# A change to a kernel

A Trainium2 kernel in Tile for eight cores. Each change is traced through the code before it is run; then its result is given, and at the end why.

## The inputs

From the reference program:

~~~python
kernel_name = 'mk_sandwich_d1_jaxref_r8_c51f67'
~~~

The reference program's inputs, by name, type and shape, before any split over the cores:

~~~text
L0_attn_hidden_states: bfloat16 [1, 1024, 256]
L0_attn_q_a_w: bfloat16 [192, 256]
L0_attn_q_a_ln_w: bfloat16 [192]
L0_attn_q_b_w: bfloat16 [3072, 192]
L0_attn_kv_a_w: bfloat16 [1088, 256]
L0_attn_kv_a_ln_w: bfloat16 [64]
L0_attn_kv_b_w: bfloat16 [4096, 64]
L0_attn_o_w: bfloat16 [256, 2048]
L0_attn_sp_q_w: bfloat16 [256, 256]
L0_attn_sp_k_w: bfloat16 [256, 256]
L0_attn_sp_v_w: bfloat16 [256, 256]
L0_attn_sp_o_w: bfloat16 [256, 256]
L0_attn_gate_w: bfloat16 [2, 256]
L0_attn_gate_b: bfloat16 [2]
L0_ffn_up_kernel: bfloat16 [256, 1024]
L0_ffn_up_bias: bfloat16 [1024]
L0_ffn_down_kernel: bfloat16 [1024, 256]
L0_ffn_down_bias: bfloat16 [256]
~~~

## The kernel

This version passes the check below.

~~~python
import numpy as np
import ml_dtypes
from concourse import bass, mybir
BF = mybir.dt.bfloat16
F32 = mybir.dt.float32
I32 = mybir.dt.int32
ACT = mybir.ActivationFunctionType
OP = mybir.AluOpType
AX = mybir.AxisListType
ROWS = ("core_a", "core_b", "hbm")
GROUPS = [list(range(8))]
SC_MAIN = 192.0 ** -0.5
SC_PAT = 0.25
L_MIN, L_MAX = 1e-25, 1e25
def input_shard_spec():
    return {
        "L0_attn_hidden_states": (None, ROWS, None),
        "L0_attn_q_b_w": (ROWS, None),
        "L0_attn_kv_b_w": (ROWS, None),
        "L0_attn_o_w": (None, ROWS),
        "L0_attn_sp_q_w": (ROWS, None),
        "L0_attn_sp_k_w": (ROWS, None),
        "L0_attn_sp_v_w": (ROWS, None),
        "L0_ffn_up_kernel": (None, ROWS),
        "L0_ffn_down_kernel": (ROWS, None),
    }
def _rope_tables():
    inv = 1.0 / 10000.0 ** (np.arange(0, 64, 2, dtype=np.float32) / 64)
    ang = np.outer(inv, np.arange(1024, dtype=np.float32)).astype(np.float32)
    ang = np.tile(ang, (4, 1)).reshape(128, 2, 512)
    sign = np.where(np.arange(128) % 64 < 32, -1.0, 1.0)[:, None, None]
    return np.stack([np.cos(ang), sign * np.sin(ang)], 2).astype(ml_dtypes.bfloat16)
def kernel(tc, ins, outs):
    nc = tc.nc
    rope_d = nc.inline_tensor(_rope_tables(), name="rope_tab")
    pid = nc.sync.partition_id()
    with (
        tc.sbuf_pool(name="sb", bufs=1) as sb,
        tc.sbuf_pool(name="pp", bufs=8) as pp,
        tc.sbuf_pool(name="fb", bufs=2) as fb,
        tc.psum_pool(name="ps", bufs=3) as ps,
        tc.psum_pool(name="pb", bufs=1) as pb,
        tc.psum_pool(name="pa", bufs=1) as pa,
        tc.manual_schedule(),
    ):
        _body(tc, nc, ins, outs[0], rope_d, pid, sb, pp, fb, ps, pb, pa)
def _body(tc, nc, ins, out_d, rope_d, pid, sb, pp, fb, ps, pb, pa):
    def s_tile(shape=(128, 2, 512), dt=F32):
        return ps.tile(list(shape), dt, name="s", tag="s")
    def a_tile(shape, dt):
        return pa.tile(shape, dt, name="a", tag="a")
    def b_tile(shape=(128, 512), dt=F32):
        return pb.tile(list(shape), dt, name="b", tag="b")
    def T(shape, dt, name):
        return sb.tile(shape, dt, name=name)
    qa = ins["L0_attn_q_a_w"]
    kva = ins["L0_attn_kv_a_w"]
    qb = ins["L0_attn_q_b_w"]
    x = T([128, 256], BF, "x")
    w1 = T([128, 256], BF, "w1")
    w2 = T([128, 256], BF, "w2")
    w3 = T([128, 256], BF, "w3")
    w4 = T([128, 256], BF, "w4")
    qbn = T([128, 2, 192], BF, "qbn")
    qbp = T([128, 192], BF, "qbp")
    kvb = T([128, 4, 64], BF, "kvb")
    lnq = T([128, 2], BF, "lnq")
    lnk = T([128, 1], BF, "lnk")
    gb = T([128, 2], BF, "gb")
    rope = T([128, 2, 2, 512], BF, "rope")
    wq = T([128, 512], BF, "wq")
    ow = T([128, 2, 256], BF, "ow")
    spo = T([128, 2, 256], BF, "spo")
    ubias = T([1, 1024], BF, "ubias")
    dbias = T([1, 256], BF, "dbias")
    qln = ins["L0_attn_q_a_ln_w"]
    nc.scalar.preload_act_table_set("abs_reciprocal_sqrt_and_small")
    nc.sync.dma_start(out=x[:], in_=ins["L0_attn_hidden_states"][0, :, :])
    nc.scalar.dma_start(out=w3[34:66, :], in_=ins["L0_attn_sp_q_w"][:, :])
    nc.sync.dma_start(out=w1[:], in_=qa[0:128, :])
    nc.sync.dma_start(out=w2[0:64, :], in_=qa[128:192, :])
    nc.scalar.dma_start(out=w3[66:98, :], in_=ins["L0_attn_sp_k_w"][:, :])
    nc.scalar.dma_start(out=qbn[:], in_=qb[:, :].rearrange("(h r) c -> r h c", h=2)[0:128])
    for hh in range(2):
        nc.sync.dma_start(out=qbp[64 * hh:64 * hh + 64, :], in_=qb[192 * hh + 128:192 * hh + 192, :])
    nc.sync.dma_start(out=gb[:], in_=ins["L0_attn_gate_b"][:].unsqueeze(0).broadcast_to([128, 2]))
    nc.sync.dma_start(out=lnq[:, 0:1], in_=qln[0:128].unsqueeze(1))
    nc.sync.dma_start(out=lnq[0:64, 1:2], in_=qln[128:192].unsqueeze(1))
    kln = ins["L0_attn_kv_a_ln_w"]
    nc.sync.dma_start(out=w4[:], in_=kva[bass.ds(pid * 128 + 64, 128), :])
    nc.sync.dma_start(out=lnk[0:64, :], in_=kln[:].unsqueeze(1))
    nc.sync.dma_start(out=lnk[64:128, :], in_=kln[:].unsqueeze(1))
    nc.sync.dma_start(out=rope[:], in_=rope_d[:, :, :, :])
    idt = T([128, 128], BF, "idt")
    ident = idt[:]
    nc.gpsimd.memset(ident, 0.0)
    nc.gpsimd.affine_select(out=ident, in_=ident, compare_op=OP.not_equal, fill=1.0, base=0,
                            pattern=[[-1, 128]], channel_multiplier=1)
    nc.gpsimd.dma_start(out=w2[64:128, :], in_=kva[0:64, :])
    nc.gpsimd.dma_start(out=w3[2:34, :], in_=ins["L0_attn_sp_v_w"][:, :])
    nc.gpsimd.dma_start(out=w3[0:2, :], in_=ins["L0_attn_gate_w"][:, :])
    nc.gpsimd.dma_start(out=kvb[:], in_=ins["L0_attn_kv_b_w"][:, :].rearrange("(g d) c -> d g c", g=4))
    zt = T([128, 512], BF, "zt")
    nc.vector.memset(zt[:], 0.0)
    def warm(t, k, n=256):
        for _ in range(k):
            nc.tensor.matmul(t, lhsT=zt[:, 0:128], rhs=zt[:, 0:n], start=True, stop=True, skip_group_check=True)
    ones = T([1, 128], BF, "ones")
    eps5 = T([128, 1], F32, "eps5")
    eps6 = T([128, 1], F32, "eps6")
    vown = T([128, 72], BF, "vown")
    PQ = T([128, 1024], BF, "PQ")
    PK = T([128, 1024], BF, "PK")
    wTp = T([128, 2, 256], BF, "wTp")
    pv = T([128, 8, 2, 17], BF, "pv")
    nc.vector.memset(eps5[:], 1e-5)
    nc.vector.memset(eps6[:], 1e-6)
    nc.vector.memset(ones[:], 1.0)
    nc.vector.memset(wTp[:], 0.0)
    wl = T([128, 2, 256], BF, "wl")
    nc.vector.memset(wl[64:128, 1, :], 0.0)
    nc.vector.memset(pv[:, :, :, 16:17], 1.0)
    onesb = T([128, 1], BF, "onesb")
    nc.vector.memset(onesb[:], 1.0)
    nc.vector.memset(vown[:, 64:72], 0.0)
    nc.vector.memset(vown[:, 64:66], 1.0)
    hT_all = T([128, 8, 2, 128], BF, "hT_all")
    hqT_all = T([128, 8, 2, 128], BF, "hqT_all")
    V = T([128, 8, 72], BF, "V")
    K0 = T([128, 8, 128], BF, "K0")
    K1 = T([128, 8, 128], BF, "K1")
    wovd = T([128, 8, 2, 256], BF, "wovd")
    upq_all = T([128, 8, 2, 128], BF, "upq_all")
    dnq_all = T([128, 8, 256], BF, "dnq_all")
    rc0 = T([128, 8, 64], BF, "rc0")
    rc1 = T([128, 8, 64], BF, "rc1")
    rcp = T([128, 8, 32], BF, "rcp")
    fl_all = T([128, 8, 16], BF, "fl_all")
    res_all = T([128, 8, 256], BF, "res_all")
    cc_ctx = tc.collective(replica_groups=GROUPS, shared_outs=[hT_all[:], hqT_all[:], V[:], K0[64:128], K1[0:64],
                           wovd[:], upq_all[:], dnq_all[:], rc0[:], rc1[:], rcp[:], res_all[:], fl_all[:]], sems=14)
    with cc_ctx as cc:
        sems = list(cc.sems)
        def send(dst, src, pat, sem, rearr=False):
            kw = {"rearrange" if rearr else "repeat": pat}
            return cc.remote_dma_broadcast_einops(dst, src, remote_sem=sem, **kw)
        def stats(src, name):
            st = T([128, 6], F32, name + "st")
            mv = T([128, 2], F32, name + "mv")
            rs = T([128, 1], F32, name + "rs")
            nc.vector.bn_stats(out=st[:], in_=src)
            nc.vector.bn_aggr(out=mv[:], in_=st[:])
            nc.scalar.activation(out=rs[:], in_=mv[:, 1:2], func=ACT.Abs_reciprocal_sqrt, bias=eps5[:])
            nc.scalar.preload_act_table_set("natural_log_exp_and_others")
            return mv, rs
        mv, rs = stats(x[:], "l0")
        h = T([128, 256], BF, "h")
        for c in range(2):
            cs = slice(128 * c, 128 * c + 128)
            nc.vector.tensor_scalar(out=h[:, cs], in0=x[:, cs], scalar1=mv[:, 0:1], scalar2=rs[:], op0=OP.subtract, op1=OP.mult)
        wT = T([128, 2, 354], BF, "wT")
        tw = b_tile((128, 2, 512), BF)
        dz = s_tile()
        m1 = s_tile()
        warm(dz[:, 0, :], 6, 512)
        for c in range(2):
            nc.tensor.transpose(tw[:, c, 0:128], w1[:, 128 * c:128 * c + 128], ident)
        hT = T([128, 2, 128], BF, "hT")
        ht_ps = a_tile([128, 128], BF)
        nc.tensor.transpose(ht_ps[:], h[:, 0:128], ident)
        nc.tensor.matmul(dz[:, 1, 0:128], lhsT=h[:, 128:256], rhs=ident, start=True, stop=True)
        nc.vector.tensor_copy(hT[:, 0, :], ht_ps[:])
        nc.vector.tensor_copy(hT[:, 1, :], dz[:, 1, 0:128])
        tw3 = a_tile([128, 2, 98], BF)
        for c in range(2):
            nc.tensor.transpose(tw3[:, c, :], w3[0:98, 128 * c:128 * c + 128], ident[0:98, 0:98])
        for c in range(2):
            nc.tensor.transpose(tw[:, c, 128:256], w2[:, 128 * c:128 * c + 128], ident)
        i0 = [send(hT_all[:, :, c, :], hT[:, c, :], "R p n -> S p R n", sems[12 * c]) for c in range(2)]
        nc.scalar.copy(wT[:, :, 256:290], tw3[:, :, 0:34])
        wv = wTp[:].rearrange("p c (k r h d) -> p c k r h d", k=2, r=2, h=2)
        for k in range(2):
            for r in range(2):
                nc.scalar.copy(wv[:, :, k, r, :, 0:16], tw3[:, :, 34 + 32 * k:66 + 32 * k].rearrange("p c (h d) -> p c h d", h=2))
        nc.vector.tensor_copy(wT[:, :, 0:256], tw[:, :, 0:256])
        nat = a_tile([128, 512], F32)
        warm(dz[:, 0, :], 1, 512)
        warm(dz[:, 0, 0:256], 1)
        for c in range(2):
            nc.tensor.matmul(nat[:, 0:258], lhsT=hT[:, c, :], rhs=wT[:, c, 0:258], start=(c == 0), stop=(c == 1))
        for c, n in ((0, 128), (1, 64)):
            cs = slice(128 * c, 128 * c + n)
            for col, wd, l, r in ((0, 64, qbp[:, cs], ident[:, 0:64]), (64, 64, qbn[:, 0, cs], kvb[:, 0, :]),
                                  (128, 64, qbn[:, 1, cs], kvb[:, 2, :]), (192, 64, qbp[:, cs], ident[:, 64:128])):
                nc.tensor.matmul(m1[0:n, c, col:col + wd], lhsT=l, rhs=r, start=(col == 0), stop=True, skip_group_check=True)
        mw = T([128, 2, 256], BF, "mw")
        nc.vector.memset(mw[64:128, 1, :], 0.0)
        nc.vector.tensor_copy(mw[:, 0, :], m1[:, 0, 0:256])
        nc.vector.tensor_copy(mw[0:64, 1, :], m1[0:64, 1, 0:256])
        ss = T([128, 2], F32, "ss")
        junk = T([128, 192], BF, "junk")
        rr = T([128, 2], F32, "rr")
        gt = T([128, 6], F32, "gt")
        nc.scalar.activation(out=junk[:], in_=nat[:, 0:192], func=ACT.Square, scale=192.0 ** -0.5, accum_out=ss[:, 0:1])
        nc.scalar.activation(out=junk[:, 0:64], in_=nat[:, 192:256], func=ACT.Square, scale=0.125, accum_out=ss[:, 1:2])
        nc.scalar.activation(out=rr[:], in_=ss[:], func=ACT.Ln, bias=eps6[:])
        nc.scalar.activation(out=rr[:], in_=rr[:], func=ACT.Exp, scale=-0.5)
        nc.vector.tensor_tensor(out=gt[:, 0:2], in0=nat[:, 256:258], in1=gb[:], op=OP.add)
        nc.vector.tensor_tensor(out=gt[:, 2:3], in0=gt[:, 1:2], in1=gt[:, 0:1], op=OP.subtract)
        nc.vector.tensor_tensor(out=gt[:, 3:4], in0=gt[:, 0:1], in1=gt[:, 1:2], op=OP.subtract)
        def proj(dst, wtile, cols, src, g):
            for c in range(2):
                nc.tensor.matmul(dst, lhsT=wtile[:, c, cols], rhs=src[:, 4 * g:4 * g + 4, c, :], start=(c == 0), stop=(c == 1))
        def half(g):
            return slice(512 * g, 512 * g + 512)
        pqt = s_tile()[:, 0, :]
        pkt = s_tile()[:, 0, :]
        for c in range(2):
            cc.wait_inc(sems[12 * c], i0[c], acquire=[hT_all[:, :, c, :]])
            for q, t in enumerate((pqt, pkt)):
                nc.tensor.matmul(t, lhsT=wTp[:, c, 128 * q:128 * q + 128], rhs=hT_all[:, 0:4, c, :], start=(c == 0), stop=(c == 1))
        nc.scalar.copy(PQ[:, half(0)], pqt)
        nc.scalar.activation(out=gt[:, 2:4], in_=gt[:, 2:4], func=ACT.Exp)
        hq = T([128, 256], BF, "hq")
        hqT = T([128, 2, 128], BF, "hqT")
        cT = T([128, 128], BF, "cT")
        cdup = T([128, 2, 64], BF, "cdup")
        nc.vector.tensor_copy(PK[:, 0:256], pkt[:, 0:256])
        nc.vector.tensor_copy(PK[:, 256:512], pkt[:, 256:512])
        nc.vector.tensor_scalar(out=hq[:], in0=h[:], scalar1=rr[:, 0:1], scalar2=None, op0=OP.mult)
        nc.vector.tensor_scalar(out=cdup[:], in0=nat[:, 192:256].unsqueeze(1).broadcast_to([128, 2, 64]), scalar1=rr[:, 1:2],
                                scalar2=None, op0=OP.mult)
        wk = T([128, 2, 128], BF, "wk")
        Wq = T([128, 2, 256], BF, "Wq")
        nc.gpsimd.tensor_tensor(out=wl[:, 0, :], in0=w1[:], in1=lnq[:, 0:1].broadcast_to([128, 256]), op=OP.mult)
        nc.gpsimd.tensor_tensor(out=wl[0:64, 1, :], in0=w2[0:64, :], in1=lnq[0:64, 1:2].broadcast_to([64, 256]), op=OP.mult)
        Q0 = T([128, 1024], BF, "Q0")
        Q1 = T([128, 1024], BF, "Q1")
        owT = T([128, 2, 256], BF, "owT")
        spoT = T([128, 2, 256], BF, "spoT")
        G = T([128, 8, 2], F32, "G")
        ctx = T([128, 2, 8, 64], BF, "ctx")
        ctp = T([128, 8, 32], BF, "ctp")
        RA = {}
        def bg_wk():
            wkt = a_tile([128, 2, 128], BF)
            for c in range(2):
                nc.tensor.transpose(wkt[:, c, :], w4[:, 128 * c:128 * c + 128], ident)
            nc.vector.tensor_copy(wk[:], wkt[:])
        def bg_hq():
            hqct = a_tile([128, 3, 128], BF)
            for c in range(2):
                nc.tensor.transpose(hqct[:, c, :], hq[:, 128 * c:128 * c + 128], ident)
            nc.tensor.transpose(hqct[:, 2, :], cdup[:].rearrange("p a b -> p (a b)"), ident)
            nc.vector.tensor_copy(hqT[:], hqct[:, 0:2, :])
            RA["i1"] = send(hqT_all[:], hqT[:], "R p c n -> S p R c n", sems[1])
            nc.vector.tensor_scalar(out=cT[:], in0=hqct[:, 2, :], scalar1=lnk[:], scalar2=None, op0=OP.mult)
            i = send(K0[64:128], cT[64:128, :], "R p n -> S p R n", sems[1])
            i += send(K1[0:64], cT[0:64, :], "R p n -> S p R n", sems[1])
            RA["i1"] += i
        def bg_pk1():
            t = s_tile()
            proj(t[:, 0, :], wTp, slice(128, 256), hT_all, 1)
            RA["pk1"] = t
        def ev_pk1():
            nc.vector.tensor_copy(PK[:, half(1)], RA["pk1"][:, 0, :])
        def bg_m2():
            m2 = b_tile((128, 2, 256), F32)
            for f in range(2):
                for c in range(2):
                    nc.tensor.matmul(m2[:, f, :], lhsT=wl[:, c, 128 * f:128 * f + 128], rhs=mw[:, c, :], start=(f == 0 and c == 0),
                                     stop=(c == 1), skip_group_check=True)
            RA["m2"] = m2
        def ev_m2():
            nc.vector.tensor_copy(Wq[:], RA["m2"][:])
        def bg_pq1():
            t = b_tile()
            proj(t[:], wTp, slice(0, 128), hT_all, 1)
            nc.vector.tensor_copy(PQ[:, half(1)], t[:])
        def bg_pv():
            pvt = a_tile([128, 8, 2, 16], F32)
            for r in range(8):
                for c in range(2):
                    nc.tensor.matmul(pvt[:, r], lhsT=hT_all[:, r, c, :], rhs=wT[:, c, 258:290], start=(r == 0 and c == 0),
                                     stop=(c == 1), skip_group_check=True)
            nc.vector.tensor_copy(pv[:, :, :, 0:16], pvt[:])
        def rot_load(dst, src, p0, n):
            for a in range(p0, p0 + n, 64):
                nc.sync.dma_start(out=dst[a:a + 32, :], in_=src[a + 32:a + 64, :])
                (nc.gpsimd if n > 64 else nc.sync).dma_start(out=dst[a + 32:a + 64, :], in_=src[a:a + 32, :])
        def bg_k(g):
            t = b_tile()
            proj(t[:], wk, slice(0, 128), hT_all, g)
            ra, rb = RA["k", g] = T([128, 512], BF, f"rak{g}"), T([128, 512], BF, f"rbk{g}")
            nc.vector.tensor_copy(ra[:], t[:])
            rot_load(rb, ra, 0, 128)
        def fin_k(g, part):
            ra, rb = RA["k", g]
            if part == 0:
                nc.gpsimd.tensor_tensor(out=ra[:], in0=ra[:], in1=rope[:, g, 0, :], op=OP.mult)
                nc.gpsimd.tensor_tensor(out=rb[:], in0=rb[:], in1=rope[:, g, 1, :], op=OP.mult)
                return
            for b, K in enumerate((K0, K1)):
                rs_ = slice(64 * b, 64 * b + 64)
                nc.vector.tensor_tensor(out=K[rs_, 4 * g:4 * g + 4, :].rearrange("p a b -> p (a b)"), in0=ra[rs_, :], in1=rb[rs_, :],
                                        op=OP.add)
        QB = (Q0, Q1)
        def bg_q(g, j):
            t = b_tile()
            proj(t[:], Wq, slice(128 * j, 128 * j + 128), hqT_all, g)
            if j == 0:
                RA["q", g] = T([128, 512], BF, f"rbq{g}")
            nc.vector.tensor_copy(QB[j][:, half(g)], t[:])
            rot_load(RA["q", g], QB[j][:, half(g)], 64 * j, 64)
        def fin_q(g, part):
            rb = RA["q", g]
            eng = nc.gpsimd if part else nc.vector
            Q = QB[part]
            rs_ = slice(64 * part, 64 * part + 64)
            eng.tensor_tensor(out=rb[rs_, :], in0=rb[rs_, :], in1=rope[rs_, g, 1, :], op=OP.mult)
            eng.tensor_tensor(out=Q[rs_, half(g)], in0=Q[rs_, half(g)], in1=rope[rs_, g, 0, :], op=OP.mult)
            eng.tensor_tensor(out=Q[rs_, half(g)], in0=Q[rs_, half(g)], in1=rb[rs_, :], op=OP.add)
        def bg_gate0():
            nc.vector.tensor_copy(vown[:, 0:64], cdup[:, 0, :])
        xc = T([128, 256], F32, "xc")
        vxe = T([128, 1], F32, "vxe")
        def bg_gate2():
            nc.gpsimd.tensor_scalar(out=vxe[:], in0=mv[:, 1:2], scalar1=1e-5, scalar2=None, op0=OP.add)
            nc.gpsimd.tensor_scalar(out=xc[:], in0=x[:], scalar1=mv[:, 0:1], scalar2=None, op0=OP.subtract)
            nc.vector.tensor_scalar(out=gt[:, 2:4], in0=gt[:, 2:4], scalar1=1.0, scalar2=None, op0=OP.add)
            nc.vector.reciprocal(gt[:, 0:2], gt[:, 2:4])
            nc.vector.tensor_copy(vown[:, 66:68], gt[:, 0:2])
            nc.vector.tensor_tensor(out=vown[:, 68:70], in0=gt[:, 0:2], in1=vown[:, 66:68], op=OP.subtract)
        def bg_bgloads():
            nc.sync.dma_start(out=wq[:, 0:256].rearrange("p (c n) -> p c n", c=2),
                              in_=ins["L0_ffn_up_kernel"][:, :].rearrange("(c p) n -> p c n", p=128))
            nc.sync.dma_start(out=wq[:, 256:512], in_=ins["L0_ffn_down_kernel"][:, :])
            nc.sync.dma_start(out=ow[:], in_=ins["L0_attn_o_w"][:, :].rearrange("(c p) n -> p c n", p=128))
            nc.sync.dma_start(out=spo[:], in_=ins["L0_attn_sp_o_w"][:, :].rearrange("(c p) n -> p c n", p=128))
            nc.sync.dma_start(out=ubias[:], in_=ins["L0_ffn_up_bias"][:].unsqueeze(0))
            nc.sync.dma_start(out=dbias[:], in_=ins["L0_ffn_down_bias"][:].unsqueeze(0))
        def bg_owT(src, dst):
            t = a_tile([128, 2, 256], BF)
            for c in range(2):
                for d in range(2):
                    nc.tensor.transpose(t[:, d, 128 * c:128 * c + 128], src[:, c, 128 * d:128 * d + 128], ident)
            nc.vector.tensor_copy(dst[:], t[:])
        wov = T([128, 2, 256], BF, "wov")
        wsum = T([128, 2, 2], F32, "wsum")
        def centre(w, k):
            p = nc.gpsimd if k else nc.vector
            nc.vector.tensor_reduce(out=wsum[:, k, :], in_=w[:], axis=AX.X, op=OP.add)
            p.tensor_scalar(out=wsum[:, k, :], in0=wsum[:, k, :], scalar1=1.0 / 256, scalar2=None, op0=OP.mult)
            for d in range(2):
                p.tensor_scalar(out=w[:, d, :], in0=w[:, d, :], scalar1=wsum[:, k, d:d + 1], scalar2=None, op0=OP.subtract)
        def bg_wov():
            t = b_tile((128, 2, 256), F32)
            for hd in range(2):
                for d in range(2):
                    nc.tensor.matmul(t[64 * d:64 * d + 64, hd, :], lhsT=kvb[:, 2 * hd + 1, :], rhs=owT[:, hd, :],
                                     start=(hd == 0), stop=True, skip_group_check=True)
            nc.vector.tensor_scalar(out=wov[:], in0=t[:], scalar1=lnk[:], scalar2=None, op0=OP.mult)
        wt = T([128, 16, 32], BF, "wt")
        am = T([128, 16], F32, "am")
        iv = T([128, 16], F32, "iv")
        xq = T([128, 16, 32], F32, "xq")
        c2 = T([128, 16, 32], F32, "c2")
        c4 = T([128, 16, 32], F32, "c4")
        wqq = T([128, 512], BF, "wqq")
        dbs = T([1, 1], F32, "dbs")
        def bg_quant():
            v = p = nc.vector
            yield v.transpose(wt[:].rearrange("p a b -> p (a b)"), wq[:])
            yield v.tensor_reduce(out=am[:], in_=wt[:], axis=AX.X, op=OP.max, apply_absolute_value=True)
            v.tensor_scalar(out=am[:], in0=am[:], scalar1=1e-30, scalar2=None, op0=OP.max)
            v.tensor_scalar(out=am[:].bitcast(I32), in0=am[:].bitcast(I32), scalar1=0x7F800000, scalar2=None, op0=OP.bitwise_and)
            v.reciprocal(iv[:], am[:])
            v.tensor_scalar(out=iv[:], in0=iv[:], scalar1=4.0 * (1.0 + 2.0 ** -10), scalar2=None, op0=OP.mult)
            yield v.tensor_scalar(out=am[:], in0=am[:], scalar1=0.25, scalar2=None, op0=OP.mult)
            yield p.tensor_tensor(out=xq[:], in0=wt[:], in1=iv[:].unsqueeze(2).broadcast_to([128, 16, 32]), op=OP.mult)
            yield v.tensor_scalar(out=xq[:], in0=xq[:], scalar1=6.0, scalar2=-6.0, op0=OP.min, op1=OP.max)
            yield v.tensor_scalar(out=c2[:].bitcast(I32), in0=xq[:].bitcast(I32), scalar1=0x7F800000, scalar2=None, op0=OP.bitwise_and)
            yield v.tensor_scalar(out=c2[:], in0=c2[:], scalar1=1.0, scalar2=None, op0=OP.max)
            yield v.scalar_tensor_tensor(out=c4[:], in0=c2[:], scalar=1.5 * 2.0 ** 22, in1=xq[:], op0=OP.mult, op1=OP.add)
            yield v.scalar_tensor_tensor(out=xq[:], in0=c2[:], scalar=-1.5 * 2.0 ** 22, in1=c4[:], op0=OP.mult, op1=OP.add)
            yield v.tensor_tensor(out=wt[:], in0=xq[:], in1=am[:].unsqueeze(2).broadcast_to([128, 16, 32]), op=OP.mult)
            v.transpose(wqq[:], wt[:].rearrange("p a b -> p (a b)"))
            dq = wqq[:, 256:512]
            v.tensor_reduce(out=am[:, 0:1], in_=dq, axis=AX.X, op=OP.add)
            v.tensor_scalar(out=am[:, 0:1], in0=am[:, 0:1], scalar1=1.0 / 256, scalar2=None, op0=OP.mult)
            yield v.tensor_scalar(out=dq, in0=dq, scalar1=am[:, 0:1], scalar2=None, op0=OP.subtract)
        def bg_dbias():
            nc.vector.tensor_reduce(out=dbs[:], in_=dbias[:], axis=AX.X, op=OP.add)
            nc.gpsimd.tensor_scalar(out=dbs[:], in0=dbs[:], scalar1=1.0 / 256, scalar2=None, op0=OP.mult)
            nc.gpsimd.tensor_scalar(out=dbias[:], in0=dbias[:], scalar1=dbs[:], scalar2=None, op0=OP.subtract)
        def post(at, sfx, hooks=()):
            v = nc.vector
            v1, rs1, rs2, cv, t1 = (T([128, 1], F32, n + sfx) for n in ("v1", "rs1", "rs2", "cv", "t1"))
            jk = T([128, 256], BF, "jk" + sfx)
            jq = T([128, 256], BF, "jq" + sfx)
            y1 = T([128, 256], F32, "y1" + sfx)
            nc.scalar.activation(out=jq[:], in_=at, func=ACT.Square, scale=1.0 / 16, accum_out=v1[:])
            v.scalar_tensor_tensor(out=jk[:], in0=at, scalar=2.0 / 256, in1=xc[:], op0=OP.mult, op1=OP.mult, accum_out=cv[:])
            nc.scalar.activation(out=rs1[:], in_=v1[:], func=ACT.Abs_reciprocal_sqrt, bias=eps5[:])
            v.tensor_scalar(out=t1[:], in0=v1[:], scalar1=rs1[:], scalar2=cv[:], op0=OP.mult, op1=OP.add)
            nc.scalar.activation(out=rs2[:], in_=t1[:], func=ACT.Abs_reciprocal_sqrt, scale=rs1[:], bias=vxe[:])
            nc.scalar.preload_act_table_set("gelu_apprx_tanh_and_others")
            h2 = T([128, 256], BF, "h2" + sfx)
            h2T = T([128, 2, 128], BF, "h2T" + sfx)
            dg = T([128, 128], BF, "dg" + sfx)
            for f in hooks[0:1]:
                f(None)
            v.scalar_tensor_tensor(out=h2[:], in0=at, scalar=rs1[:], in1=xc[:], op0=OP.mult, op1=OP.add)
            v.tensor_scalar(out=dg[:], in0=ident, scalar1=rs2[:], scalar2=None, op0=OP.mult)
            v.scalar_tensor_tensor(out=y1[:], in0=at, scalar=rs1[:], in1=x[:], op0=OP.mult, op1=OP.add)
            FS = ((0, 2), (2, 4), (4, 6), (6, 8))
            ups = [s_tile((128, 4, 128)), s_tile((128, 4, 128)), s_tile((128, 8, 128))]
            warm(b_tile()[:], 4, 512)
            bt = b_tile((128, 4, 128))
            ups.append(bt[:, 2:4, :])
            for (f0, f1), up in zip(FS, ups):
                for f in range(f0, f1):
                    nc.tensor.matmul(up[:, f - f0, :], lhsT=ubias[:, 128 * f:128 * f + 128], rhs=ones[:], start=(f == f0),
                                     stop=False, skip_group_check=True)
            h2_ps = (bt[:, 0, :], ups[2][:, 4, :])
            dn = a_tile([128, 512], F32)
            dno = dn[:, 0:256]
            for f in hooks[1:2]:
                f(ups[2][0:1, 6, 0:1])
            for c in range(2):
                nc.tensor.matmul(h2_ps[c], lhsT=h2[:, 128 * c:128 * c + 128], rhs=dg[:], start=(c == 1), stop=True, skip_group_check=True)
            nc.tensor.matmul(dno, lhsT=ones[:], rhs=dbias[:], start=True, stop=False)
            for c in range(2):
                v.tensor_copy(h2T[:, c, :], h2_ps[c])
            for f in hooks[2:]:
                f(ups[2][0:1, 6, 0:1])
            gT = T([128, 8, 128], BF, "gT" + sfx)
            for (f0, f1), up, order in zip(FS, ups, ("a0 a1 a2 b0 b1", "a3 b2 b3", "a4 a5 b4 b5", "a6 a7 b6 b7")):
                for o in order.split():
                    f, c = int(o[1]), int(o[0] == "b")
                    k = next(k for k, (u0, u1) in enumerate(FS) if u0 <= f < u1)
                    nc.tensor.matmul(ups[k][:, f - FS[k][0], :], lhsT=upq_all[:, f, c, :], rhs=h2T[:, c, :], start=False,
                                     stop=(c == 1), skip_group_check=True)
                nc.scalar.activation(out=gT[:, f0:f1, :], in_=up[:, 0:f1 - f0, :], func=ACT.Gelu_apprx_tanh)
            nc.scalar.preload_act_table_set("abs_reciprocal_sqrt_and_small")
            for f in range(8):
                nc.tensor.matmul(dno, lhsT=gT[:, f, :], rhs=dnq_all[:, f, :], start=False, stop=(f == 7))
            st3, mv3, rs3 = (T([128, k], F32, n + sfx) for k, n in ((6, "st3"), (2, "mv3"), (1, "rs3")))
            res = T([128, 256], BF, "res" + sfx)
            v.bn_stats(out=st3[:], in_=dno)
            v.bn_aggr(out=mv3[:], in_=st3[:])
            nc.scalar.activation(out=rs3[:], in_=mv3[:, 1:2], func=ACT.Abs_reciprocal_sqrt, bias=eps5[:])
            v.scalar_tensor_tensor(out=res[:], in0=dno, scalar=rs3[:], in1=y1[:], op0=OP.mult, op1=OP.add)
            return res
        K0f = K0[:].rearrange("p a b -> p (a b)")
        K1f = K1[:].rearrange("p a b -> p (a b)")
        P = lambda g: [("p", g, b, kp) for kp in range(4) for b in range(2)]
        M = lambda g, b: [("m", g, b, kp) for kp in range(4)]
        steps = P(0) + P(1) + M(0, 0) + M(1, 0) + M(0, 1) + M(1, 1)
        accs = {}
        used = set()
        def s_mm(sts):
            ts = [s_tile() for _ in sts]
            for t, (kind, g, b, kp) in zip(ts, sts):
                for j in range(2):
                    kk, qq = ((K0f, Q0[:]), (K1f, Q1[:]))[b] if kind == "m" else (PK[:], PQ[:])
                    rg = slice(0, 128) if kind == "m" else slice(64 * j + 32 * b, 64 * j + 32 * b + 32)
                    kt = 2 * kp + j
                    nc.tensor.matmul(t[:, j, :], lhsT=kk[rg, 128 * kt:128 * kt + 128], rhs=qq[rg, half(g)], start=True, stop=True)
            ps_ = []
            for t, st in zip(ts, sts):
                p = pp.tile([128, 2, 512], BF, name="p", tag="p")
                for qs in (slice(0, 384), slice(384, 512)) if st == steps[-1] else (slice(0, 512),):
                    nc.scalar.activation(out=p[:, :, qs], in_=t[:, :, qs], func=ACT.Exp, scale=(SC_PAT if st[0] == "p" else SC_MAIN))
                ps_.append(p)
            return ps_
        def acc_of(kind, g, b, qt):
            key = ("p",) if kind == "p" else (g, b, qt // 3 if g and b else 0)
            if key not in accs:
                accs[key] = b_tile() if kind == "m" and (g == 0 or key[2]) else a_tile([128, 512], F32)
            return key, accs[key]
        def pv_mm(st, p):
            kind, g, b, kp = st
            for qts in ((0, 1, 2), (3,)) if st == steps[-1] else ((0, 1, 2, 3),):
                for j in range(2):
                    kt = 2 * kp + j
                    for qt in qts:
                        key, acc = acc_of(kind, g, b, qt)
                        if kind == "m":
                            o = acc[:, 65 * qt:65 * qt + 65]
                            v = V[:, kt, 0:65]
                        else:
                            o = acc[:, 136 * b + 68 * g + 17 * qt:136 * b + 68 * g + 17 * qt + 17]
                            v = pv[:, kt, b, :]
                        nc.tensor.matmul(o, lhsT=p[:, j, 128 * qt:128 * qt + 128], rhs=v, start=(key not in used),
                                         stop=(kt == 7), skip_group_check=True)
                        used.add(key)
        RL = T([128, 6, 8], F32, "RL")
        rlg = T([128, 6, 8], F32, "rlg")
        nc.vector.memset(RL[:, 0:4, 4:8], 1.0)
        def fin_p():
            a = accs[("p",)][:, 0:272].rearrange("p (b q c) -> p b q c", b=2, c=17)
            rl, rg = (t[:, 4:6, :] for t in (RL, rlg))
            nc.vector.reciprocal(rl, a[:, :, :, 16])
            nc.vector.tensor_tensor(out=rg, in0=rl, in1=G[:, :, 1].unsqueeze(1).broadcast_to([128, 2, 8]), op=OP.mult)
            nc.vector.tensor_tensor(out=ctp[:].rearrange("p q (b c) -> p b q c", b=2), in0=a[:, :, :, 0:16],
                                    in1=rg.unsqueeze(3).broadcast_to([128, 2, 8, 16]), op=OP.mult)
        def fin_m(g, b):
            parts = []
            for h, q0, q1 in ((0, 0, 3), (1, 3, 4)) if g and b else ((0, 0, 4),):
                a = accs[(g, b, h)][:, 65 * q0:65 * q1].rearrange("p (q c) -> p q c", c=65)
                parts.append((a, RL[:, 2 * g + b, q0:q1], rlg[:, 2 * g + b, q0:q1], slice(4 * g + q0, 4 * g + q1), q1 - q0))
            for a, rl, rg, q, n in parts:
                nc.vector.reciprocal(rl, a[:, :, 64])
            for a, rl, rg, q, n in parts:
                nc.vector.tensor_tensor(out=rg, in0=rl, in1=G[:, q, 0], op=OP.mult)
            for a, rl, rg, q, n in parts:
                nc.vector.tensor_tensor(out=ctx[:, b, q, :], in0=a[:, :, 0:64], in1=rg.unsqueeze(2).broadcast_to([128, n, 64]), op=OP.mult)
        qz = bg_quant()
        def quant(n):
            for _ in range(n):
                next(qz, None)
        fl = T([128, 4], F32, "fl")
        flb = T([128, 16], BF, "flb")
        fcol = T([128, 1], BF, "fcol")
        flag = T([1, 1], I32, "flag")
        def flag_send():
            v = nc.vector
            r = RL[:].rearrange("p a b -> p (a b)")
            v.tensor_reduce(out=fl[:, 0:1], in_=r, axis=AX.X, op=OP.max)
            v.tensor_reduce(out=fl[:, 1:2], in_=r, axis=AX.X, op=OP.min)
            v.tensor_scalar(out=fl[:, 0:1], in0=fl[:, 0:1], scalar1=1.0 / L_MIN, scalar2=None, op0=OP.is_le)
            v.scalar_tensor_tensor(out=fl[:, 2:3], in0=fl[:, 1:2], scalar=1.0 / L_MAX, in1=fl[:, 0:1], op0=OP.is_ge, op1=OP.mult)
            v.tensor_scalar(out=flb[:], in0=fl[:, 2:3].broadcast_to([128, 16]), scalar1=-1.0, scalar2=1.0, op0=OP.mult, op1=OP.add)
            i = send(fl_all[:], flb[:], "R p n -> S p R n", sems[10])
            cc.wait_inc(sems[10], i, acquire=[fl_all[:]])
        def flag_reduce(t):
            nc.vector.tensor_reduce(out=fcol[:], in_=fl_all[:, :, 0], axis=AX.X, op=OP.max)
        def flag_sum(t):
            nc.tensor.matmul(t, lhsT=fcol[:], rhs=onesb[:], start=True, stop=True, skip_group_check=True)
        def flag_copy(t):
            nc.vector.tensor_copy(flag[:], t)
        t3 = {}
        def pair_copy():
            w = wovd[64:128].rearrange("p (i a) b n -> p i a b n", a=2)
            nc.gpsimd.tensor_copy(w[:, :, 0], w[:, :, 1])
        cxT = T([128, 10, 128], BF, "cxT")
        def tr4(src, n, k):
            t = s_tile((128, 4, 128), BF)
            for j in range(n):
                nc.tensor.transpose(t[:, j, :], src(j), ident)
            return t
        W = {}
        def ev_p0():
            cc.wait_inc(sems[1], RA["i1"], acquire=[hqT_all[:], K0[64:128], K1[0:64]])
        def ev_v():
            W["i3"] = send(V[:], vown[:], "R p n -> S p R n", sems[3])
        def ev_vw():
            cc.wait_inc(sems[3], W["i3"], acquire=[V[:]])
        def ev_G():
            nc.vector.tensor_tensor(out=G[:], in0=V[:, :, 66:68], in1=V[:, :, 68:70], op=OP.add)
        def ev_wov():
            W["iw"] = send(wovd[:], wov[:], "R p b n -> S p R b n", sems[4])
        def ev_quant():
            i = send(upq_all[:], wqq[:, 0:256].rearrange("p (c n) -> p c n", c=2), "R p c n -> S p R c n", sems[5])
            i += send(dnq_all[:], wqq[:, 256:512], "R p n -> S p R n", sems[5])
            cc.wait_inc(sems[5], i, acquire=[upq_all[:], dnq_all[:]])
        def ev_ctp():
            i = send(rcp[:], ctp[:], "R p S f -> S p R f", sems[6], True)
            cc.wait_inc(sems[6], i, acquire=[rcp[:]])
        def ev_c0():
            i = W["iw"] + send(rc0[:], ctx[:, 0], "R p S f -> S p R f", sems[4], True)
            cc.wait_inc(sems[4], i, acquire=[wovd[:], rc0[:]])
        def tr_p():
            t = tr4(lambda j: rcp[:, 4 * j:4 * j + 4, :].rearrange("p a b -> p (a b)"), 2, 0)
            nc.vector.tensor_copy(cxT[:, 8:10, :], t[:, 0:2, :])
        def tr_0():
            t = tr4(lambda j: rc0[:, 2 * j:2 * j + 2, :].rearrange("p a b -> p (a b)"), 4, 0)
            nc.vector.tensor_copy(cxT[:, 0:4, :], t[:])
        L = lambda f, *a: (lambda: f(*a))
        bg = {
            0: [bg_pk1, bg_hq, bg_m2, ev_m2, ev_pk1, bg_gate0, bg_bgloads, ev_p0],
            2: [bg_wk, bg_pq1],
            4: [bg_pv, L(bg_k, 0)],
            5: [L(quant, 1)],
            6: [L(bg_k, 1)],
            7: [L(quant, 1)],
            8: [L(bg_q, 0, 0), L(fin_k, 0, 0)],
            9: [bg_gate2, ev_v, L(quant, 1)],
            10: [L(bg_q, 1, 0), L(fin_k, 1, 0)],
            11: [L(fin_k, 0, 1)],
            12: [L(bg_q, 0, 1), L(fin_q, 0, 0)],
            13: [L(fin_k, 1, 1)],
            14: [L(bg_q, 1, 1), ev_vw, ev_G],
            15: [L(fin_q, 1, 0), L(fin_q, 0, 1)],
            17: [L(quant, 1)],
            18: [ev_ctp],
            19: [L(quant, 1)],
            20: [L(bg_owT, ow, owT), L(centre, owT, 0), L(fin_q, 1, 1), L(quant, 1)],
            22: [L(quant, 1)],
            23: [],
            24: [bg_wov, ev_wov, bg_dbias],
            25: [ev_c0, L(quant, 1)],
            26: [L(quant, 1)],
            27: [L(bg_owT, spo, spoT), pair_copy, L(centre, spoT, 1)],
            28: [L(quant, 1)],
            29: [L(quant, 1)],
            30: [L(quant, 9)],
        }
        after_pv = {
            15: [fin_p],
            19: [lambda: fin_m(0, 0)],
            23: [lambda: fin_m(1, 0)],
            27: [lambda: fin_m(0, 1)],
            31: [lambda: fin_m(1, 1)],
        }
        pend = []
        def pop():
            m, a, b = pend.pop(0)
            pv_mm(a, b)
            for f in after_pv.get(m, ()):
                f()
        n = 0
        while n < len(steps):
            m, lag = (2, {4: 6, 6: 5}.get(n, 4)) if steps[n][0] == "p" else (1, 3 if n >= 30 else 2)
            pend += [(n + k, steps[n + k], p) for k, p in enumerate(s_mm(steps[n:n + m]))]
            for k in range(n, n + m):
                for _ in range(min(2, len(pend) - lag - (n + m - 1 - k))):
                    pop()
                for f in bg.get(k, ()):
                    f()
            n += m
        while pend:
            pop()
        i = send(rc1[:], ctx[:, 1], "R p S f -> S p R f", sems[8], True)
        nc.scalar.preload_act_table_set("abs_reciprocal_sqrt_and_small")
        att = a_tile([128, 512], F32)
        at = att[:, 0:256]
        tr_p()
        tr_0()
        warm(s_tile()[:, 0, :], 3, 512)
        for r in range(2):
            nc.tensor.matmul(at, lhsT=cxT[:, 8 + r, :], rhs=spoT[:, r, :], start=(r == 0), stop=False)
        for r in range(4):
            nc.tensor.matmul(at, lhsT=cxT[:, r, :], rhs=wovd[:, 2 * r, 0, :], start=False, stop=False)
        cc.wait_inc(sems[8], i, acquire=[rc1[:]])
        flag_send()
        ev_quant()
        ts = [s_tile((128, 128), BF), s_tile((128, 128), BF), s_tile((128, 128), BF), b_tile((128, 128), BF)]
        for r, t in enumerate(ts):
            nc.tensor.transpose(t[:], rc1[:, 2 * r:2 * r + 2, :].rearrange("p a b -> p (a b)"), ident)
        for r, t in enumerate(ts):
            (nc.scalar.copy if r == 2 else nc.vector.tensor_copy)(cxT[:, 4 + r, :], t[:])
        for r in range(4):
            nc.tensor.matmul(at, lhsT=cxT[:, 4 + r, :], rhs=wovd[:, 2 * r, 1, :], start=False, stop=(r == 3))
        res = post(at, "", (flag_reduce, flag_sum, flag_copy))
        rr_ = [slice(a, b) for a, b in ((0, 16), (16, 48), (48, 80), (80, 112), (112, 128))]
        sk = [sems[k] for k in (9, 11, 13, 2, 7)]
        i = [send(res_all[rows], res[rows, :], "R p n -> S p R n", sk[k]) for k, rows in enumerate(rr_)]
        for k, rows in enumerate(rr_):
            cc.wait_inc(sk[k], i[k], acquire=[res_all[rows]])
            (nc.sync if k % 2 else nc.scalar).dma_start(out=out_d[0, :, :].rearrange("(r p) d -> p r d", p=128)[rows], in_=res_all[rows])
    bad = nc.values_load(flag[0:1, 0:1], min_val=0, max_val=1024)
    with tc.If(bad > 0):
        for hd in range(4):
            b, pat = hd % 2, hd >= 2
            kk, qq = (PK[32 * b:32 * b + 32], PQ[32 * b:32 * b + 32]) if pat else ((K0f, Q0[:]), (K1f, Q1[:]))[b]
            sc = SC_PAT if pat else SC_MAIN
            w = 17 if pat else 65
            for qt in range(8):
                nm_ = f"{hd}{qt}"
                t = s_tile()
                for j in range(2):
                    nc.tensor.matmul(t[:, j, :], lhsT=qq[:, 128 * qt:128 * qt + 128], rhs=kk[:, 512 * j:512 * j + 512], start=True, stop=True)
                mx = fb.tile([128, 2], F32, name="mx", tag="mx")
                nc.vector.tensor_reduce(out=mx[:, 0:1], in_=t[:], axis=AX.XY, op=OP.max)
                nc.vector.tensor_scalar(out=mx[:, 1:2], in0=mx[:, 0:1], scalar1=-sc, scalar2=None, op0=OP.mult)
                p = fb.tile([128, 1024], BF, name="fp", tag="fp")
                nc.scalar.activation(out=p[:].rearrange("p (a b) -> p a b", a=2), in_=t[:], func=ACT.Exp, bias=mx[:, 1:2], scale=sc)
                tp = b_tile((128, 8, 128), BF)
                for kt in range(8):
                    nc.tensor.transpose(tp[:, kt, :], p[:, 128 * kt:128 * kt + 128], ident)
                pT = fb.tile([128, 8, 128], BF, name="fpT", tag="fpT")
                nc.vector.tensor_copy(pT[:], tp[:])
                o = a_tile([128, 512], F32)
                for kt in range(8):
                    nc.tensor.matmul(o[:, 0:w], lhsT=pT[:, kt, :], rhs=pv[:, kt, b, :] if pat else V[:, kt, 0:65],
                                     start=(kt == 0), stop=(kt == 7))
                rl = fb.tile([128, 2], F32, name="frl", tag="frl")
                nc.vector.reciprocal(rl[:, 0:1], o[:, w - 1:w])
                nc.vector.tensor_tensor(out=rl[:, 1:2], in0=rl[:, 0:1], in1=G[:, qt, 1 if pat else 0:2 if pat else 1], op=OP.mult)
                dst = ctp[:, qt, 16 * b:16 * b + 16] if pat else ctx[:, b, qt, :]
                nc.vector.tensor_scalar(out=dst, in0=o[:, 0:w - 1], scalar1=rl[:, 1:2], scalar2=None, op0=OP.mult)
        with tc.collective(replica_groups=GROUPS, shared_outs=[rc0[:], rc1[:], rcp[:], res_all[:]], sems=2) as cc:
            sems = list(cc.sems)
            i = send(rcp[:], ctp[:], "R p S f -> S p R f", sems[0], True)
            i += send(rc0[:], ctx[:, 0], "R p S f -> S p R f", sems[0], True)
            i += send(rc1[:], ctx[:, 1], "R p S f -> S p R f", sems[0], True)
            cc.wait_inc(sems[0], i, acquire=[rcp[:], rc0[:], rc1[:]])
            for src, n, c0, k in ((rcp, 2, 8, 4), (rc0, 4, 0, 2), (rc1, 4, 4, 2)):
                t = tr4(lambda j: src[:, k * j:k * j + k, :].rearrange("p a b -> p (a b)"), n, 0)
                nc.vector.tensor_copy(cxT[:, c0:c0 + n, :], t[:, 0:n, :])
            nc.scalar.preload_act_table_set("abs_reciprocal_sqrt_and_small")
            att = a_tile([128, 512], F32)
            at = att[:, 0:256]
            for r in range(10):
                rhs = spoT[:, r - 8, :] if r >= 8 else wovd[:, 2 * (r % 4), r // 4, :]
                nc.tensor.matmul(at, lhsT=cxT[:, r, :], rhs=rhs, start=(r == 0), stop=(r == 9))
            res = post(at, "f")
            i = send(res_all[:], res[:], "R p n -> S p R n", sems[1])
            cc.wait_inc(sems[1], i, acquire=[res_all[:]])
        nc.sync.dma_start(out=out_d[0, :, :].rearrange("(r p) d -> p r d", p=128), in_=res_all[:])
~~~

## The check

Each version is built for the chip and then run in the instruction-level simulator with its race detector on. The run must end, and the outputs must be finite and agree with the reference within bounds. A version can fail by a data race, a semaphore race, a deadlock, NaN or inf, wrong values, a read of memory that it has not written, or a refusal by the build. The simulator fills memory that was never written with NaN and refuses most reads of bytes that still belong to an earlier tile. Tile gives a tile its slot at its first write; tiles of one tag take their slots in the order in which the code first writes them, while other ready work may be reordered; a deadlock over slots is found when the kernel is built. The race detector takes semaphore waits and drains, with what follows from them, as order. Queue order serves between TensorE's matmuls and transposes, except in the row-tile case below; on another engine it does not order a compute instruction's write after an earlier compute instruction's read, whatever the distance. It also counts as data races, when nothing orders them, two engines on one PSUM bank and 32-partition quadrant, reads included; two matmuls from different row tiles of one tiling mode into one bank and quadrant; and two Pool instructions in which different Q7 cores both read or both write the same 16 partitions, the cores being counted from each operand's start partition. A wait on an engine's compute instruction covers its earlier compute instructions. Most reads of SBUF or PSUM bytes last written under another tensor's name are refused, padding included.

## Change 1, to the kernel above

~~~diff
--- before.py
+++ after.py
@@ -81,8 +81,7 @@
     nc.sync.dma_start(out=w2[0:64, :], in_=qa[128:192, :])
     nc.scalar.dma_start(out=w3[66:98, :], in_=ins["L0_attn_sp_k_w"][:, :])
     nc.scalar.dma_start(out=qbn[:], in_=qb[:, :].rearrange("(h r) c -> r h c", h=2)[0:128])
-    for hh in range(2):
-        nc.sync.dma_start(out=qbp[64 * hh:64 * hh + 64, :], in_=qb[192 * hh + 128:192 * hh + 192, :])
+    nc.sync.dma_start(out=qbp[0:64, :], in_=qb[128:192, :])
     nc.sync.dma_start(out=gb[:], in_=ins["L0_attn_gate_b"][:].unsqueeze(0).broadcast_to([128, 2]))
     nc.sync.dma_start(out=lnq[:, 0:1], in_=qln[0:128].unsqueeze(1))
     nc.sync.dma_start(out=lnq[0:64, 1:2], in_=qln[128:192].unsqueeze(1))
@@ -154,6 +153,7 @@
             nc.scalar.preload_act_table_set("natural_log_exp_and_others")
             return mv, rs
         mv, rs = stats(x[:], "l0")
+        nc.scalar.dma_start(out=qbp[64:128, :], in_=qb[320:384, :])
         h = T([128, 256], BF, "h")
         for c in range(2):
             cs = slice(128 * c, 128 * c + 128)
~~~

### Trace

1. Hunk 1 removes the two-trip loop that loaded `qbp` on the sync queue and leaves `qbp[0:64, :]` from `qb[128:192, :]` on sync. Hunk 2 adds, after `stats(x[:], "l0")`, a load of `qbp[64:128, :]` from `qb[320:384, :]` on the scalar queue. Only SBUF tensor `qbp` [128, 192] BF and the input `qb` are touched. No PSUM bank, pool tag or collective semaphore changes.

2. Are the slices the same bytes? In the removed loop, hh=0 gives `qbp[0:64]` from `qb[0 + 128:0 + 192]`, which is rows 128..191. hh=1 gives `qbp[64:128]` from `qb[192 + 128:192 + 192]`, which is rows 320..383. The new slices are 128:192 and 320:384, so both halves match row for row. `qb` is sharded in rows; `qb[:, :].rearrange("(h r) c -> r h c", h=2)[0:128]` with `qbn` [128, 2, 192] requires 2·192 = 384 rows of 192 columns. Row 383 is the last one and lies in bounds.

3. Who reads `qbp`, and does the write come first in program order? The readers are the `m1` matmuls: `(0, 64, qbp[:, cs], ident[:, 0:64])` and `(192, 64, qbp[:, cs], ident[:, 64:128])`, for c=0 columns 0..127 and c=1 columns 128..191. Both read all 128 partitions. These stand after the `nat` matmuls, well below `mv, rs = stats(x[:], "l0")`. The new DMA is therefore traced before the first read, and Tile records a read-after-write from it to the matmul. The matmul now depends on two DMAs from different issuing queues; before, it depended on two DMAs from one. Tile generates the waits for these reads from the access history, so each DMA is waited for. No hand-made wait counted those loads.

4. Could the scalar-queue DMA be illegal? The dtypes match: other inputs such as `w3` are loaded the same way into BF tiles from scalar, and `qbn`, also BF, loads from this very `qb` on `nc.scalar`. There is thus no cast, which would need GpSimd. The Trainium skill's DMA page places plain copies on SP or ACT as HWDGE. Sixty-four rows of 192 elements, 384 bytes each, stay far below the 65,535 descriptor limit.

5. Does the DMA's place on the ACT queue form a cycle? With `tc.manual_schedule()`, the position in the code would matter. The ACT order becomes: `rs` activation, preload of `natural_log_exp_and_others`, the DMA on `qbp`, then `nc.scalar.copy(wT[:, :, 256:290], ...)`. The DMA waits for nothing written by later work: `qbp` has no earlier reader or writer on partitions 64..127, and the input has no writer. The activation before it waits on `mv`, which waits on the load of `x` from sync; that load does not wait on ACT. The `x` load heads the sync queue. No loop of waits appears.

6. Could the DMA between `preload_act_table_set` and the next ACTIVATE disturb the table set? The DMA issue is not an ACTIVATE and changes no table. The later `ACT.Square`, `ACT.Ln` and `ACT.Exp` still follow the same preload.

7. Is there a write-write overlap? The sync DMA writes partitions 0..63 and the scalar DMA 64..127, disjoint. Does some other tile share the bytes? `sb` has bufs=1 and each name is its own tile, first written here as before; the sync load to `qbp[0:64]` still gives the tile its slot first, at the same place in the code. The order of slots is unchanged.

8. Is any part left unwritten? 0..63 and 64..127 cover all 128 partitions and 192 columns each, so the m1 lhsT reads have no NaN bytes.

9. Collective region: the added DMA is traced inside `with cc_ctx as cc:` whereas the old one stood before it. Does the collective restrict local DMAs? `bg_bgloads` issues `nc.sync.dma_start` loads of weights within the same block, and the output stores use `nc.scalar.dma_start` in it too. `qbp` is not in `shared_outs`, so no remote core writes it, and the 14 `sems` are untouched. The DMA's completion is tracked by Tile's own semaphores.

10. Timing: the second half lands later, about 2 µs after an ACTIVATE that needs the statistics. `m1` may start later, delaying `mw` and TensorE work behind it, but the remote sends `i0` were issued before and each `cc.wait_inc` still counts its own increments. Delay alone alters no value.

11. The riskiest new access is the scalar-queue write of `qbp[64:128, :]` read by the `m1` matmuls. It is closed by its position above those matmuls and Tile's tracked dependency, with identical source rows. No fault was found in the printed lines, so the forecast is that the change passes.

Verdict before the run: it passes the check (chance of passing: 95 in 100).

### Result

The version passed the check.

## Why change 1 passed

A near version read memory that it had not written, or went out of bounds:

~~~text
concourse.bass_interp.WorkerFailure: Worker process crashed during simulation: 1 (exit code 1), 2 (exit code 1), 3 (exit code 1), 4 (exit code 1), 5 (exit code 1), 6 (exit code 1), 7 (exit code 1), 8 (exit code 1)
Worker 1 raised ValueError: qbp_122: access pattern [[12288, 2], [1, 12288]] at element offset 0, with 2-byte elements, spans bytes [0, 24576) of each partition, counted from the tensor's first byte there, but the tensor's bytes there are [0, 384). On trn2 a run past the end does not wrap into the next partition: it lands on whatever is allocated after the tensor in the same one. Keep the access inside the tensor, or allocate one tensor that covers the whole range
[cut]
~~~

From that version to this one:

~~~diff
--- before.py
+++ after.py
@@ -82,5 +82,5 @@
     nc.scalar.dma_start(out=w3[66:98, :], in_=ins["L0_attn_sp_k_w"][:, :])
     nc.scalar.dma_start(out=qbn[:], in_=qb[:, :].rearrange("(h r) c -> r h c", h=2)[0:128])
-    nc.sync.dma_start(out=qbp[:].rearrange("(h r) c -> h r c", h=2), in_=qb[:, :].rearrange("(h r) c -> h r c", h=2)[:, 128:192, :])
+    nc.sync.dma_start(out=qbp[0:64, :], in_=qb[128:192, :])
     nc.sync.dma_start(out=gb[:], in_=ins["L0_attn_gate_b"][:].unsqueeze(0).broadcast_to([128, 2]))
     nc.sync.dma_start(out=lnq[:, 0:1], in_=qln[0:128].unsqueeze(1))
@@ -154,4 +154,5 @@
             return mv, rs
         mv, rs = stats(x[:], "l0")
+        nc.scalar.dma_start(out=qbp[64:128, :], in_=qb[320:384, :])
         h = T([128, 256], BF, "h")
         for c in range(2):
~~~

It could most easily have broken in how the second 64 partitions of `qbp` are addressed. The near version loaded all of `qbp` in one DMA through `qbp[:].rearrange("(h r) c -> h r c", h=2)`. Its message gives the pattern `[[12288, 2], [1, 12288]]`: 12288 is 64 rows of 192 elements, so dim 0 has 2 entries and the 64 rows have become a run inside the partition. The run spans 24576 bytes where the tensor has 384. The rule comes from the message, and the Trainium skill's SBUF and DMA pages state it too: partitions come from dim 0 alone, and later dims run along the same partition.

This version writes `qbp[0:64, :]` and `qbp[64:128, :]` separately. Dim 0 steps one row, with 64 entries of 384 bytes. The sources `qb[128:192, :]` and `qb[320:384, :]` are those of the removed loop at `hh` 0 and 1. The only `h=2` split of `qb` that is left is the one in the load of `qbn`, on the DRAM side.

Moving the second half to the scalar queue is safe because it is still traced before the `m1` matmuls, whose `lhsT` is `qbp[:, cs]`. Tile orders each read after both DMAs. The DMA itself needs nothing that later ACT work produces.

On a chip. No chip run of this version is shown, and a pass in the simulator leaves that open.

The trace in hindsight. Steps 2, 3 and 8 decided it: same rows, written before the `m1` matmuls, all 128 partitions covered. Step 2's reason for the bounds is false: the 192 in `qbn` [128, 2, 192] counts columns, and that load takes only 128 rows of each half, so it does not require 384 rows. Row 383 is in bounds because the removed loop already read rows 320..383 in a version that passed. Step 10's "the remote sends `i0` were issued before" is true of the `m1` matmuls, but not of the added DMA: the line `i0 = [send(...)]` stands after it, as do all the sends. The conclusion holds because the DMA waits on none of them and each count is unchanged. Its "about 2 µs" was not run. The trace never asked whether dim 0 alone carries the partitions, the point on which the near version failed; step 7's disjoint ranges fit that rule without naming it. The pass settles the doubts in steps 5 and 9 for the simulator only.

To carry over. When a change splits or merges an SBUF-side DMA, check that each access pattern carries its partitions in dim 0 alone, that the pieces together cover what the matmuls read, and that each is traced before that read.
